# A change to a kernel

A Trainium2 kernel in raw Bass. Each change is traced through the code before it is run; then its result is given, and at the end why.

## The inputs

From the reference program:

~~~python
kernel_name = 'mk_hybrid_d4_jaxref_r8_e2a317'
~~~

The reference program's inputs, by name, type and shape:

~~~text
L0_attn_a_x: float32 [4, 512, 128]
L0_attn_a_rms1_w: float32 [128]
L0_attn_a_rms2_w: float32 [128]
L0_attn_a_in_proj_w: float32 [512, 128]
L0_attn_a_conv_w: float32 [256, 4]
L0_attn_a_conv_b: float32 [256]
L0_attn_a_x_proj_w: float32 [40, 256]
L0_attn_a_dt_proj_w: float32 [256, 8]
L0_attn_a_dt_proj_b: float32 [256]
L0_attn_a_A_log: float32 [256, 16]
L0_attn_a_D_skip: float32 [256]
L0_attn_a_out_proj_w: float32 [128, 256]
L0_attn_a_fc1_w: float32 [256, 128]
L0_attn_a_fc1_b: float32 [256]
L0_attn_a_fc2_w: float32 [256, 256]
L0_attn_a_fc2_b: float32 [256]
L0_attn_a_fc3_w: float32 [128, 256]
L0_attn_a_fc3_b: float32 [128]
L0_attn_b_Wq: float32 [128, 128]
L0_attn_b_bq: float32 [128]
L0_attn_b_Wk: float32 [128, 128]
L0_attn_b_bk: float32 [128]
L0_attn_b_Wv: float32 [128, 128]
L0_attn_b_bv: float32 [128]
L0_attn_b_Wo: float32 [128, 128]
L0_attn_b_bo: float32 [128]
L0_ffn_weight: float32 [128, 128]
L0_ffn_alpha: float32 [1]
L0_ffn_bias: float32 [128]
L1_attn_a_Wq: float32 [128, 128]
L1_attn_a_Wk: float32 [128, 128]
L1_attn_a_Wv: float32 [128, 128]
L1_attn_a_Wo: float32 [128, 128]
L1_attn_a_bo: float32 [128]
L1_attn_b_Wq: float32 [16, 128, 64]
L1_attn_b_Wk: float32 [16, 128, 64]
L1_attn_b_Wv: float32 [16, 128, 64]
L1_attn_b_Wp: float32 [1024, 128]
L1_attn_b_bp: float32 [128]
L1_ffn_k0: bool [256, 512]
L1_ffn_k1: bool [512, 512]
L1_ffn_k2: bool [512, 128]
L1_ffn_s0: float32 []
L1_ffn_s1: float32 []
L1_ffn_s2: float32 []
L2_attn_a_WQ: float32 [128, 128]
L2_attn_a_WK: float32 [128, 128]
L2_attn_a_WV: float32 [128, 128]
L2_attn_b_Wq: float32 [128, 128]
L2_attn_b_bq: float32 [128]
L2_attn_b_Wk: float32 [128, 128]
L2_attn_b_bk: float32 [128]
L2_attn_b_Wv: float32 [128, 128]
L2_attn_b_bv: float32 [128]
L2_attn_b_Wo: float32 [128, 128]
L2_attn_b_bo: float32 [128]
L2_ffn_gate_w: float32 [128, 8]
L2_ffn_gate_b: float32 [8]
L2_ffn_w1: float32 [8, 128, 512]
L2_ffn_b1: float32 [8, 512]
L2_ffn_w2: float32 [8, 512, 128]
L2_ffn_b2: float32 [8, 128]
L3_attn_a_norm_w: float32 [128]
L3_attn_a_norm_b: float32 [128]
L3_attn_a_W_in: float32 [128, 512]
L3_attn_a_conv_w: float32 [256, 4]
L3_attn_a_conv_b: float32 [256]
L3_attn_a_x_proj_w: float32 [256, 33]
L3_attn_a_dt_w: float32 [256]
L3_attn_a_dt_b: float32 [256]
L3_attn_a_A_log: float32 [256, 16]
L3_attn_a_D: float32 [256]
L3_attn_a_W_out: float32 [256, 128]
L3_attn_b_Wq: float32 [128, 128]
L3_attn_b_bq: float32 [128]
L3_attn_b_Wk: float32 [128, 128]
L3_attn_b_bk: float32 [128]
L3_attn_b_Wv: float32 [128, 128]
L3_attn_b_bv: float32 [128]
L3_attn_b_W1: float32 [128, 128]
L3_attn_b_b1: float32 [128]
L3_attn_b_W2: float32 [128, 16]
L3_attn_b_b2: float32 [16]
L3_ffn_w_gate: int32 [384, 128]
L3_ffn_w_up: int32 [384, 128]
L3_ffn_w_down: int32 [128, 384]
~~~

## The kernel

This version passes the check below. Parts that the changes do not touch are left out, as marked.

~~~python
from contextlib import ExitStack
import concourse.bass as bass
from concourse import mybir
P = 128
BATCH = 4
T = 512
NB = 2
H = 16
DH = P // H
KT = T // P
DI = 2 * P
NS = 16
# ... lines 13 to 15 left out
HE = 64
# ... lines 17 to 30 left out
    def w(self, name, a=0, n=None):
        rows, c0, width = self.cols[name]
        return self.weights[0:rows, c0 + a:c0 + a + (width - a if n is None else n)]
# ... lines 34 to 61 left out
class Norm:
    def __init__(self, st, mean_bank, var_bank, out=None):
        self.g, self.mb, self.vb = st.g, mean_bank, var_bank
        self.out = out if out is not None else st.g.xn
# ... lines 66 to 72 left out
        self.done = st.sem("ln_done")
    def tensor(self, pe):
        g = self.g
        for b in range(NB):
            pe.matmul(g.ps[:, self.mb[b], :], g.w("centre"), g.xs[:, b, :], start=True, stop=True).then_inc(self.centred, 1)
# ... lines 78 to 80 left out
    def scalar(self, act):
# ... lines 82 to 86 left out
        for b in range(NB):
# ... lines 88 to 90 left out
            act.activation(self.sq[:, b, :], self.sq[:, b, :], ACT.Exp, scale=-0.5).then_inc(self.rstd, 1)
    def vector(self, dve):
        g = self.g
        for b in range(NB):
            dve.wait_ge(self.rstd, b + 1)
            dve.tensor_tensor(self.out[:, b, :], g.ps[:, self.mb[b], :], self.sq[:, b, :], ALU.mult).then_inc(self.done, 1)
def prepare(g, wd, boold, intd):
    nc = g.nc
    with Stage(g, "prep") as st:
# ... lines 100 to 110 left out
        with nc.Block() as block:
# ... lines 112 to 158 left out
            def _(act):
# ... lines 160 to 163 left out
                act.activation(g.A[:, :, :], g.A[:, :, :], ACT.Copy, scale=-1.0).then_inc(a_ready, 1)
def load_x(g, x_dram, i):
    with Stage(g, "load") as st:
        landed = st.sem("landed")
        with g.nc.Block() as block:
            @block.sync
            def _(sp):
                st.clear_spent(sp)
                sp.sem_clear(g.stored)
                sp.dma_start(g.xs[:, :, :], x_dram[bass.ds(i * NB, NB), :, :].rearrange("b p t -> p b t")).then_inc(landed, 16)
                sp.wait_ge(landed, 16)
def store_x(g, out_dram, i):
    with Stage(g, "store") as st:
        with g.nc.Block() as block:
            @block.sync
            def _(sp):
                st.clear_spent(sp)
                sp.dma_start(out_dram[bass.ds(i * NB, NB), :, :].rearrange("b p t -> p b t"), g.xs[:, :, :]).then_inc(g.stored, 16)
                sp.wait_ge(g.stored, 16)
def ternary_ffn(g, name):
    with Stage(g, name) as st:
        ln = Norm(st, (0, 1), (2, 3))
        out_ready, added = st.sem("out_ready"), st.sem("added")
        with g.nc.Block() as block:
# ... lines 188 to 191 left out
            def _(pe):
                ln.tensor(pe)
                for b in range(NB):
                    pe.wait_ge(ln.done, b + 1)
                    pe.matmul(g.ps[:, 4 + b, :], g.tern[:, :], g.xn[:, b, :], start=True, stop=True).then_inc(out_ready, 1)
# ... lines 197 to 200 left out
            def _(dve):
                ln.vector(dve)
                for b in range(NB):
                    dve.wait_ge(out_ready, b + 1)
                    dve.scalar_tensor_tensor(out=g.xs[:, b, :], in0=g.ps[:, 4 + b, :], scalar=g.w("f0_b"), in1=g.xs[:, b, :],
                                             op0=ALU.add, op1=ALU.add).then_inc(added, 1)
def connection_ffn(g, name):
    w0, w1, w2 = g.conn[:, 0:FF], g.conn[:, FF:FF + FT * FF], g.conn[:, FF + FT * FF:]
    with Stage(g, name) as st:
        ln = Norm(st, (0, 4), (1, 5))
        h = st.sb("h", [P, NB, FT, T])
        hidden, relu, out_ready, added = st.sem("hidden"), st.sem("relu"), st.sem("out_ready"), st.sem("added")
        with g.nc.Block() as block:
# ... lines 214 to 217 left out
            def _(pe):
                ln.tensor(pe)
                for b in range(NB):
                    pe.wait_ge(ln.done, b + 1)
                    for f in range(FT):
                        mm = pe.matmul(g.ps[:, 4 * b + f, :], w0[:, f * P:(f + 1) * P], g.xn[:, b, :], start=True, stop=True)
# ... lines 224 to 237 left out
            def _(act):
                ln.scalar(act)
                for layer in range(2):
                    for b in range(NB):
                        act.wait_ge(hidden, layer * NB + b + 1)
                        act.activation(h[:, b, :, :], g.ps[:, 4 * b:4 * b + FT, :], ACT.Relu, scale=g.s2x[:, layer:layer + 1]).then_inc(relu, 1)
            @block.vector
            def _(dve):
                ln.vector(dve)
                for b in range(NB):
                    dve.wait_ge(out_ready, b + 1)
                    dve.scalar_tensor_tensor(out=g.xs[:, b, :], in0=g.ps[:, 4 * b, :], scalar=g.w("f1_s", 2, 1), in1=g.xs[:, b, :],
                                             op0=ALU.mult, op1=ALU.add).then_inc(added, 1)
def gated_ffn(g, name):
    NH = HID // P
    wg, wu, wd = g.gated[:, 0:HID], g.gated[:, HID:2 * HID], g.gated[:, 2 * HID:]
    with Stage(g, name) as st:
        ln = Norm(st, (0, 4), (1, 5))
# ... lines 256 to 258 left out
        with g.nc.Block() as block:
# ... lines 260 to 263 left out
            def _(pe):
                ln.tensor(pe)
                for b in range(NB):
                    pe.wait_ge(ln.done, b + 1)
                    for f in range(NH):
                        mm = pe.matmul(g.ps[:, 4 * b + f, :], wg[:, f * P:(f + 1) * P], g.xn[:, b, :], start=True, stop=True)
                    mm.then_inc(gate_ready, 1)
                for b in range(NB):
                    pe.wait_ge(half, b + 1)
                    for f in range(NH):
                        mm = pe.matmul(g.ps[:, 4 * b + f, :], wu[:, f * P:(f + 1) * P], g.xn[:, b, :], start=True, stop=True)
# ... lines 275 to 281 left out
            def _(act):
                ln.scalar(act)
                for b in range(NB):
                    act.wait_ge(gate_ready, b + 1)
                    act.activation(th[:, b, :, :], g.ps[:, 4 * b:4 * b + NH, :], ACT.Tanh, scale=0.5).then_inc(tanh_ready, 1)
            @block.vector
            def _(dve):
# ... lines 289 to 298 left out
                for b in range(NB):
                    dve.wait_ge(out_ready, b + 1)
                    dve.tensor_tensor(g.xs[:, b, :], g.xs[:, b, :], g.ps[:, 4 * b + 3, :], ALU.add).then_inc(added, 1)
def expert_ffn(g, name):
    NT = NB * KT
    with Stage(g, name) as st:
        ln = Norm(st, (4, 5), (6, 7))
# ... lines 306 to 322 left out
        with g.nc.Block() as block:
# ... lines 324 to 331 left out
            def _(pe):
                ln.tensor(pe)
                for b in range(NB):
                    pe.wait_ge(ln.done, b + 1)
                    for t in range(KT):
                        mm = pe.matmul(gate[:, b * KT + t, :], g.xn[:, b, t * P:(t + 1) * P], g.w("e2_gw"), start=True, stop=True)
                mm.then_inc(gate_ready, 1)
                def hidden_products(n):
# ... lines 340 to 342 left out
                    for f in range(FT):
                        if n >= 1:
                            pe.wait_ge(relu, (n - 1) * FT + f + 1)
                        elif f == 0:
                            pe.wait_ge(picks, 1)
                        pe.matmul(g.ps[:, f, :], w1[:, e, f * P:(f + 1) * P], g.xn[:, b, :], start=True, stop=True).then_inc(hidden, 1)
# ... lines 349 to 371 left out
            def _(act):
# ... lines 373 to 381 left out
                for n in range(steps):
                    act.wait_ge(spread, n + 1)
                    act.activation(masks[:, n // E, n % E, :], g.ps[:, 4 + n % 2, :], ACT.Copy).then_inc(mask_in, 1)
# ... lines 385 to 418 left out
            def _(pool):
                pool.wait_ge(ln.done, NB)
                for n in range(steps):
# ... lines 422 to 425 left out
                    pool.tensor_tensor(g.xs[:, b, :], g.xs[:, b, :], part[:, n % 2, :], ALU.add).then_inc(added, 1)
def single_head_attention(g, name):
    scale = P ** -0.5
    with Stage(g, name) as st:
        ln = Norm(st, (0, 1), (2, 3))
# ... lines 431 to 440 left out
        proj, proj_in = st.sem("proj"), st.sem("proj_in")
# ... lines 442 to 444 left out
        with g.nc.Block() as block:
# ... lines 446 to 449 left out
            def _(pe):
                ln.tensor(pe)
                for b in range(NB):
                    at = 4 - 4 * b
                    pe.wait_ge(ln.done, b + 1)
                    pe.matmul(g.ps[:, at, :], g.w("s2_wq"), g.xn[:, b, :], start=True, stop=True).then_inc(proj, 1)
                    pe.matmul(g.ps[:, at + 1, :], g.w("s2_wk"), g.xn[:, b, :], start=True, stop=True).then_inc(proj, 1)
                    for t in range(KT):
                        mm = pe.matmul(g.ps[:, at + 2, t * P:(t + 1) * P], g.xn[:, b, t * P:(t + 1) * P], g.w("s2_wv"), start=True, stop=True)
                    mm.then_inc(proj, 1)
                pe.wait_ge(proj_in, 3 * NB)
                def scores(n):
                    b, t = n // KT, n % KT
                    if n >= 2:
                        pe.wait_ge(scaled, n - 1)
                    pe.matmul(g.ps[:, n % 2, 0:(t + 1) * P], q[:, b, t * P:(t + 1) * P], k[:, b, 0:(t + 1) * P],
                              start=True, stop=True).then_inc(score, 1)
                scores(0)
                for n in range(NB * KT):
                    b, t = n // KT, n % KT
                    if n + 1 < NB * KT:
                        scores(n + 1)
# ... lines 472 to 482 left out
            def _(act):
                ln.scalar(act)
                for b in range(NB):
                    at = 4 - 4 * b
                    act.wait_ge(proj, 3 * b + 3)
                    act.activation(q[:, b, :], g.ps[:, at, :], ACT.Copy).then_inc(proj_in, 1)
                    act.activation(k[:, b, :], g.ps[:, at + 1, :], ACT.Copy).then_inc(proj_in, 1)
                    act.activation(v[:, b, :, :], g.ps[:, at + 2, :].rearrange("p (t c) -> p t c", c=P), ACT.Copy).then_inc(proj_in, 1)
                for n in range(NB * KT):
# ... lines 492 to 497 left out
                    if n >= 1:
# ... lines 499 to 502 left out
                        act.activation(prt[:, (n - 1) % 2, 0:w, :], g.ps[:, 2 + (n - 1) % 2, 0:w * P].rearrange("p (t c) -> p t c", c=P),
                                       ACT.Copy).then_inc(turned_in, 1)
# ... lines 505 to 507 left out
                act.activation(prt[:, (n - 1) % 2, :, :], g.ps[:, 2 + (n - 1) % 2, :].rearrange("p (t c) -> p t c", c=P),
                               ACT.Copy).then_inc(turned_in, 1)
            @block.vector
            def _(dve):
                ln.vector(dve)
                for n in range(NB * KT):
# ... lines 514 to 518 left out
                    dve.tensor_scalar(s[:, n % 2, 0:w], g.ps[:, n % 2, 0:w], scale, None, ALU.mult).then_inc(scaled, 1)
# ... lines 520 to 534 left out
                for b in range(NB):
                    dve.wait_ge(out_ready, (b + 1) * KT)
                    dve.tensor_tensor(g.xs[:, b, :], g.xs[:, b, :], g.ps[:, 4 + b, :], ALU.add).then_inc(added, 1)
def linear_attention(g, name):
    NT = NB * KT
    BY_DVE = 4
    with Stage(g, name) as st:
        ln = Norm(st, (0, 1), (2, 3))
# ... lines 543 to 549 left out
        at = st.sb("at", [P, 2, H, P])
# ... lines 551 to 553 left out
        proj, low, ex, feat, v_ready = (st.sem(n) for n in ("proj", "low", "ex", "feat", "v_ready"))
# ... lines 555 to 558 left out
        with g.nc.Block() as block:
# ... lines 560 to 563 left out
            def _(pe):
                ln.tensor(pe)
                def project_qk(b, bank):
                    pe.matmul(g.ps[:, bank, :], g.w("l1_wq"), g.xn[:, b, :], start=True, stop=True).then_inc(proj, 1)
                    pe.matmul(g.ps[:, bank + 1, :], g.w("l1_wk"), g.xn[:, b, :], start=True, stop=True).then_inc(proj, 1)
                def project_kv(b, bank):
                    for j, wt in enumerate(("l1_wk", "l1_wv")):
                        for t in range(KT):
                            mm = pe.matmul(g.ps[:, bank + j, t * P:(t + 1) * P], g.xn[:, b, t * P:(t + 1) * P], g.w(wt), start=True, stop=True)
                        mm.then_inc(proj, 1)
# ... lines 574 to 593 left out
                pe.wait_ge(ln.done, 1)
                project_qk(0, 4)
                project_kv(0, 6)
                pe.wait_ge(ln.done, NB)
# ... lines 598 to 605 left out
                for i in range(NT):
# ... lines 607 to 626 left out
                    for c in range(4):
                        for r in range(4):
                            mm = pe.matmul(dst[32 * r:32 * r + 32, :], vpad[:, i, 4 * r + c, :], at[:, i % 2, 4 * r + c, :],
# ... lines 630 to 652 left out
            def _(act):
                ln.scalar(act)
                def exponent(b, j, bank):
                    act.wait_ge(proj, 4 * b + j + 1)
                    if b > 0:
                        act.wait_ge(feat, 3 * (b - 1) + j + 1)
                    act.activation(e[:, j, :], g.ps[:, bank, :], ACT.Relu, scale=-1.0).then_inc(low, 1)
                    act.wait_ge(low, 3 * b + j + 1)
                    act.activation(e[:, j, :], e[:, j, :], ACT.Exp, scale=-1.0).then_inc(ex, 1)
                def take_v(b, bank):
                    act.wait_ge(proj, 4 * b + 4)
                    act.activation(v[:, b, :, :], g.ps[:, bank, :].rearrange("p (t c) -> p t c", c=P), ACT.Copy).then_inc(v_ready, 1)
# ... lines 665 to 667 left out
                def take_scores(i):
# ... lines 669 to 671 left out
                    for r in range(BY_DVE, 4):
                        ins = act.activation(at[:, i % 2, 4 * r:4 * r + 4, :], g.ps[:, 4 + r, :].rearrange("p (r c) -> p r c", c=P), ACT.Copy)
# ... lines 674 to 691 left out
            def _(pool):
# ... lines 693 to 703 left out
                for i in range(NT):
                    if BY_DVE < 4:
                        pool.wait_ge(att_copy, i + 1)
                        part = at[:, i % 2, 4 * BY_DVE:H, :]
# ... lines 708 to 715 left out
            def _(dve):
                ln.vector(dve)
                def feature(b, j, bank):
                    out = (q[:, b, :], k[:, b, :], kt[:, b, :, :].rearrange("p t c -> p (t c)"))[j]
                    dve.wait_ge(ex, 3 * b + j + 1)
                    dve.scalar_tensor_tensor(out=out, in0=g.ps[:, bank, :], scalar=0.0, in1=e[:, j, :], op0=ALU.max, op1=ALU.add).then_inc(feat, 1)
# ... lines 722 to 745 left out
                for i in range(NT):
# ... lines 747 to 749 left out
                    for r in range(BY_DVE):
                        ins = dve.tensor_tensor(at[:, i % 2, 4 * r:4 * r + 4, :], g.ps[:, 4 + r, :].rearrange("p (r c) -> p r c", c=P),
# ... lines 752 to 766 left out
                    if i == 6:
                        dve.wait_ge(out_ready, 1)
                        dve.scalar_tensor_tensor(out=g.xs[:, 0, :], in0=g.ps[:, 0, :], scalar=g.w("l1_bo"), in1=g.xs[:, 0, :],
# ... lines 770 to 772 left out
                dve.scalar_tensor_tensor(out=g.xs[:, 1, :], in0=g.ps[:, 1, :], scalar=g.w("l1_bo"), in1=g.xs[:, 1, :],
                                         op0=ALU.add, op1=ALU.add).then_inc(added, 1)
def mamba(g, name, w, variant):
# ... lines 776 to 779 left out
    B_ROW, C_ROW, SUM, DECAY = 0, 1, 2, 4
# ... lines 781 to 788 left out
    with st:
        ln = Norm(st, (0, 1), (2, 3))
# ... lines 791 to 815 left out
        def decay_banks(n):
            at = DECAY + 2 * (n % 2)
            return g.ps[:, at:at + 2, :]
# ... lines 819 to 823 left out
        with g.nc.Block() as block:
# ... lines 825 to 937 left out
            def _(act):
# ... lines 939 to 942 left out
                for b in range(NB):
# ... lines 944 to 946 left out
                    act.activation(y[:, b, 1, :], ln.sq[:, b, :], ACT.Exp, scale=-1.0).then_inc(inv_var, 1)
                    act.activation(y[:, b, 0, :], ln.sq[:, b, :], ACT.Exp, scale=-0.5).then_inc(ln.rstd, 1)
                for b in range(NB):
# ... lines 950 to 952 left out
                    act.activation(y[:, b, 1, :], y[:, b, 1, :], ACT.Exp, scale=-0.5).then_inc(again_r, 1)
# ... lines 954 to 956 left out
                def tanh_z(b):
                    act.wait_ge(z, b + 1)
                    act.activation(gate[:, b, :, :], g.ps[:, GATE[b]:GATE[b] + 2, :], ACT.Tanh, scale=0.5).then_inc(z_tanh, 1)
                def take_x(b):
                    act.wait_ge(xp, b + 1)
                    act.activation(dbc[:, b, :], g.ps[0:KP, XP[b], :], ACT.Copy).then_inc(xp_in, 1)
# ... lines 963 to 966 left out
                def dt_decay(b):
                    act.wait_ge(dt_abs, 2 * b + 2)
                    act.activation(du[:, b, :, :], du[:, b, :, :], ACT.Exp, scale=-1.0).then_inc(dt_exp, 1)
# ... lines 970 to 972 left out
                def decays(n):
# ... lines 974 to 980 left out
                    for k in range(2):
                        ins = act.activation(decay_banks(n)[:, k, 1:], dt[:, b, k, 1:], ACT.Exp, scale=g.A[:, variant, k * NS + s:k * NS + s + 1])
                    ins.then_inc(decay, 1)
                def take_b(n):
# ... lines 985 to 987 left out
                    act.activation(bs[:, n % DEEP, :], g.ps[:, B_ROW, :], ACT.Copy).then_inc(b_in, 1)
                def take_c(n):
# ... lines 990 to 992 left out
                    act.activation(cs[:, by_pool(n) % 2, :], g.ps[:, C_ROW, :], ACT.Copy).then_inc(c_in, 1)
# ... lines 994 to 1025 left out
                if variant == 0:
# ... lines 1027 to 1029 left out
                    for b in range(NB):
# ... lines 1031 to 1033 left out
                        act.activation(ln.sq[:, b, :], ln.sq[:, b, :], ACT.Exp, scale=-0.5).then_inc(rms_r, 1)
# ... lines 1035 to 1040 left out
            def _(pool):
# ... lines 1042 to 1058 left out
                def split_rows(part):
# ... lines 1060 to 1065 left out
                    elif part == 1:
# ... lines 1067 to 1094 left out
            def _(dve):
                for b in range(NB):
# ... lines 1097 to 1099 left out
                    dve.tensor_tensor(g.xn[:, b, :], g.ps[:, ln.mb[b], :], y[:, b, 0, :], ALU.mult).then_inc(ln.done, 1)
                for b in range(NB):
                    dve.wait_ge(again_r, b + 1)
                    dve.wait_ge(ln.done, b + 1)
                    dst = xin[:, b, 3:3 + T]
                    ins = dve.scalar_tensor_tensor(out=dst, in0=g.xn[:, b, :], scalar=g.w(scale_of), in1=y[:, b, 1, :], op0=ALU.mult, op1=ALU.mult)
# ... lines 1106 to 1184 left out
                if variant == 0:
                    for b in range(NB):
                        dve.wait_ge(out_ready, b + 1)
                        dve.tensor_tensor(ln.xc[:, b, :], g.xn[:, b, :], g.ps[:, 4 + b, :], ALU.add).then_inc(added, 1)
                    for b in range(NB):
# ... lines 1190 to 1193 left out
                        dve.tensor_tensor(g.xs[:, b, :], g.xs[:, b, :], ln.xc[:, b, :], ALU.add).then_inc(resid, 1)
                    for b in range(NB):
                        dve.wait_ge(mlp_h, 2 * NB + b + 1)
                        dve.wait_ge(resid, NB)
                        dve.scalar_tensor_tensor(out=g.xs[:, b, :], in0=g.ps[:, 6 + b, :], scalar=g.w("m0_fc3b"), in1=g.xs[:, b, :],
                                                 op0=ALU.add, op1=ALU.add).then_inc(resid, 1)
                else:
                    for b in range(NB):
                        dve.wait_ge(out_ready, b + 1)
                        dve.tensor_tensor(ln.sq[:, b, :], g.xn[:, b, :], g.ps[:, 4 + b, :], ALU.add).then_inc(added, 1)
                        dve.wait_ge(added, b + 1)
                        dve.tensor_tensor(g.xs[:, b, :], g.xs[:, b, :], ln.sq[:, b, :], ALU.add).then_inc(resid, 1)
# ... lines 1206 to 1210 left out
def narrow_attention(g, name, w, causal, scale):
    LEAD = 33 if causal else 28
    LAG = 4 if causal else 3
    UN = NB * 4
    SLOTS = 8 * UN
# ... lines 1216 to 1220 left out
    HALF = P // 2
    ONES_PAIR = 1.0 + 0x3F80 / 2.0 ** 23
    with Stage(g, name) as st:
        ln = Norm(st, (4, 5), (6, 7))
# ... lines 1225 to 1232 left out
        mx = st.sb("mx", [P, UN, 16])
# ... lines 1234 to 1237 left out
        att = g.xn[:, 0, :].rearrange("p (t n x) -> p t n x", n=8, x=16)
        def at(c):
            return ln.sq[:, c, :] if c < 2 else v[:, c - 2, :, :].rearrange("p t c -> p (t c)")
        proj, proj_in, v_in, zero, ones_put, vpad_ready, att_zero = (
            st.sem(n) for n in ("proj", "proj_in", "v_in", "zero", "ones_put", "vpad_ready", "att_zero"))
# ... lines 1243 to 1247 left out
        score, prob, masked, pv, copied, inverse, scaled, at_ready, added = (
            st.sem(n) for n in ("score", "prob", "masked", "pv", "copied", "inverse", "scaled", "at_ready", "added"))
# ... lines 1250 to 1252 left out
        def tops_before(s):
            return min(17 * UN, LEAD + -(-17 * s // 8))
# ... lines 1255 to 1265 left out
        with g.nc.Block() as block:
            @block.sync
            def _(sp):
# ... lines 1269 to 1291 left out
                for u in range(UN):
                    send_max(u)
                    if u + AHEAD < UN:
# ... lines 1295 to 1305 left out
            def _(pe):
                ln.tensor(pe)
                for b in range(NB):
                    pe.wait_ge(ln.done, b + 1)
                    qb, kb, vb = ((0, 1, 2), (3, 6, 7))[b]
                    pe.matmul(g.ps[:, qb, :], g.w(w + "_wq"), g.xn[:, b, :], start=True, stop=True)
                    pe.matmul(g.ps[:, kb, :], g.w(w + "_wk"), g.xn[:, b, :], start=True, stop=True).then_inc(proj, 1)
                    for t in range(KT):
                        mm = pe.matmul(g.ps[:, vb, t * P:(t + 1) * P], g.xn[:, b, t * P:(t + 1) * P], g.w(w + "_wv"), start=True, stop=True)
                    mm.then_inc(proj, 1)
# ... lines 1316 to 1319 left out
                def top_scores(e, a):
                    u, n = a // 17, a % 17
                    b, i, bank = u // 4, u % 4, next_bank(e)
                    if n == 16:
                        pe.wait_ge(top_in, e)
                        pe.transpose(g.ps[0:16, bank, 0:P], mx[:, u, :], g.w("ident")).then_inc(top, 1)
# ... lines 1326 to 1330 left out
                    pe.matmul(g.ps[:, bank, 0:span(t)], qs[r:r + HALF, b, 2 * i + c, t * P:(t + 1) * P],
                              ks[r:r + HALF, b, 2 * i + c, 0:span(t)], start=True, stop=True).then_inc(top, 1)
                def scores(s):
                    u, kt, half = s // 8, s // 2 % 4, s % 2
                    b, i, q0 = u // 4, u % 4, first(s // 2 % 4)
                    if kt == 0 and half == 0:
                        pe.wait_ge(m_rows, 64 * (u + 1))
                    if s >= 2:
                        pe.wait_ge(prob, s - 1)
                    for x in range(2):
                        r, bank = HALF * x, 2 * (s % 2) + x
                        mm = pe.matmul(g.ps[:, bank, q0:T], ks[r:r + HALF, b, 2 * i + half, kt * P:(kt + 1) * P],
                                       qs[r:r + HALF, b, 2 * i + half, q0:T], start=True, stop=True)
                    mm.then_inc(score, 1)
# ... lines 1345 to 1359 left out
                def turn(e, c):
                    bank = next_bank(e)
                    pe.wait_ge(copied, c + 1)
                    for t in range(KT):
                        mm = pe.transpose(g.ps[:, bank, t * P:(t + 1) * P], acc[:, c % 2, t * P:(t + 1) * P], g.w("ident"))
                    mm.then_inc(top, 1)
                def turn_back(e, c):
                    bank = next_bank(e)
                    pe.wait_ge(scaled, c + 1)
                    for t in range(KT):
                        mm = pe.transpose(g.ps[:, bank, t * P:(t + 1) * P], att[:, t, :, :].rearrange("p n x -> p (n x)"), g.w("ident"))
                    mm.then_inc(top, 1)
                def output(e, b):
                    bank = next_bank(e)
                    pe.wait_ge(at_ready, 2 * b + 2)
                    for c in range(2):
                        mm = pe.matmul(g.ps[:, bank, :], g.w(w + "_wo", c * P, P), at(2 * b + c), start=(c == 0), stop=(c == 1))
                    mm.then_inc(top, 1)
                pe.wait_ge(proj_in, 2 * NB)
# ... lines 1379 to 1381 left out
                for s in range(SLOTS):
                    scores(s)
# ... lines 1384 to 1398 left out
                for n in range((SLOTS - 1 - LAG) // 2 + 1, 4 * UN):
# ... lines 1400 to 1404 left out
            def _(act):
                ln.scalar(act)
                for b in range(NB):
                    act.wait_ge(proj, 2 * b + 2)
                    act.activation(v[:, b, :, :], g.ps[:, (2, 7)[b], :].rearrange("p (t c) -> p t c", c=P), ACT.Copy).then_inc(v_in, 1)
# ... lines 1410 to 1417 left out
                def copy_sums(c):
# ... lines 1419 to 1422 left out
                    act.activation(acc[:, c % 2, :], g.ps[:, 7, :], ACT.Copy).then_inc(copied, 1)
# ... lines 1424 to 1433 left out
            def _(pool):
# ... lines 1435 to 1443 left out
                pool.wait_ge(proj, 2 * NB)
                pool.memset(g.xn[:, 0, :], 0.0).then_inc(att_zero, 1)
# ... lines 1446 to 1450 left out
                pool.wait_ge(proj_in, 2 * NB)
# ... lines 1452 to 1472 left out
                if causal:
                    zero_fill = pool.to_reg(0.0)
                    cut_max(1)
                    for s in range(SLOTS):
                        drop_future(s)
                        if s % 8 == 7 and s // 8 + 2 < UN:
                            cut_max(s // 8 + 2)
                else:
                    for u in range(1, UN):
                        cut_max(u)
            @block.vector
            def _(dve):
                ln.vector(dve)
                def take(b):
                    dve.wait_ge(proj, 2 * b + 1)
                    dve.wait_ge(ln.done, NB)
                    qb, kb = ((0, 1), (3, 6))[b]
                    dve.tensor_scalar(val[b][:, 0, :], g.ps[:, qb, :], g.w(w + "_bq"), scale, ALU.add, ALU.mult).then_inc(proj_in, 1)
                    dve.tensor_scalar(val[b][:, 1, :], g.ps[:, kb, :], g.w(w + "_bk"), None, ALU.add).then_inc(proj_in, 1)
                take(0)
                dve.wait_ge(proj_in, 2)
# ... lines 1494 to 1499 left out
                take(1)
                def maxima(e, a):
                    u, n, bank = a // 17, a % 17, 4 + e % 3
                    dve.wait_ge(top, e + 1)
                    if n < 16:
                        col, t = 8 * (n % 2) + n // 2, n // 2 % 4
                        if causal:
                            dve.tensor_tensor_reduce(unmasked[:, e % 3, 0:span(t)], g.ps[:, bank, 0:span(t)], g.w("causal_row", T - span(t)), 1.0, -3e38,
                                                     ALU.add, ALU.max, mx[:, u, col:col + 1]).then_inc(top_in, 1)
                        else:
                            dve.tensor_reduce(mx[:, u, col:col + 1], g.ps[:, bank, 0:T], AX.X, ALU.max).then_inc(top_in, 1)
                        return
                    if u >= 2:
                        dve.wait_ge(m_lo, u - 1)
                    dve.tensor_scalar(mt[:, u % 2, :], g.ps[0:16, bank, 0:P], -1.0, None, ALU.mult).then_inc(top_in, 1)
                    dve.wait_ge(top_in, e + 1)
                    dve.sem_inc(max_in, 1)
                def divide(e, c):
                    rows = g.ps[:, 4 + e % 3, :].rearrange("p (t n x) -> p t n x", n=8, x=16)
                    dve.wait_ge(top, e + 1)
                    dve.reciprocal(inv[:, :, :], rows[:, :, :, DH]).then_inc(inverse, 1)
                    dve.wait_ge(inverse, c + 1)
                    dve.wait_ge(att_zero, 1)
                    dve.tensor_tensor(att[:, :, :, 0:DH], rows[:, :, :, 0:DH], bcast(inv[:, :, :], 3, DH), ALU.mult).then_inc(scaled, 1)
                    dve.wait_ge(scaled, c + 1)
                    dve.sem_inc(top_in, 1)
                def take_at(e, c):
                    dve.wait_ge(top, e + 1)
                    dve.wait_ge(cut_pool, PARTS)
                    dve.wait_ge(vpad_ready, 2 * NB)
                    dve.tensor_scalar(at(c), g.ps[:, 4 + e % 3, :], g.w(w + "_bv", c % 2, 1), None, ALU.add).then_inc(at_ready, 1)
                    dve.wait_ge(at_ready, c + 1)
                    dve.sem_inc(top_in, 1)
                def output(e, b):
                    dve.wait_ge(top, e + 1)
                    dve.scalar_tensor_tensor(out=g.xs[:, b, :], in0=g.ps[:, 4 + e % 3, :], scalar=g.w(w + "_bo"), in1=g.xs[:, b, :],
                                             op0=ALU.add, op1=ALU.add).then_inc(top_in, 1)
                for a in range(LEAD):
                    maxima(a, a)
                e = LEAD
                for s in range(SLOTS):
                    for a in range(tops_before(s), tops_before(s + 1)):
                        maxima(e, a)
                        e += 1
                    c = (s - TURN) // 16
                    if s == TURN + 16 * c and c >= 0:
                        divide(e, c)
                        e += 1
                    if s == TURN + 2 + 16 * c and c >= 0:
                        take_at(e, c)
                        e += 1
                    if s == TURN + 4 + 16 * c and c >= 0 and c % 2 == 1:
                        output(e, c // 2)
                        e += 1
                divide(e, 2 * NB - 1)
                take_at(e + 1, 2 * NB - 1)
                output(e + 2, NB - 1)
                dve.wait_ge(top_in, e + 3)
def wide_attention(g, name):
    PAIRS = H // 2
    UN = NB * PAIRS
    STEPS = UN * KT
    scale = HE ** -0.5
    with Stage(g, name) as st:
        ln = Norm(st, (0, 2), (1, 3))
        q = st.sb("q", [P, 3, T])
        k = st.sb("k", [P, 3, T])
        v = st.sb("v", [P, 4, KT, P])
        pr = st.sb("pr", [P, 2, 2, T])
        prt = st.sb("prt", [P, 2, 2, KT, T])
        m = st.sb("m", [P, 2, 2])
        mneg = st.sb("mneg", [P, 2, 2])
        total = st.sb("total", [P, 2, KT, 2])
        inv = st.sb("inv", [P, 2, KT, 2])
        invb = st.sb("invb", [P, T])
        at = st.sb("at", [P, 2, PAIRS, T])
        proj, proj_in, score, max_raw, max_in, prob, turned, turned_dve, turned_act = (
# ... lines 1577 to 1583 stand in the diff
                st.clear_spent(sp)
            @block.tensor
            def _(pe):
# ... lines 1587 to 1600 stand in the diff
                    if t == 0:
                        pe.wait_ge(proj_in, 3 * u + 2)
                    if s >= 2:
                        pe.wait_ge(prob, 2 * (s - 1))
                    for h in range(2):
                        mm = pe.matmul(g.ps[:, 2 * (s % 2) + h, :], q[HE * h:HE * h + HE, u % 3, t * P:(t + 1) * P],
                                       k[HE * h:HE * h + HE, u % 3, :], start=True, stop=True)
                    mm.then_inc(score, 1)
                def turn(s):
                    for h in range(2):
# ... lines 1611 to 1616 stand in the diff
                def products(u, j):
# ... lines 1618 to 1624 stand in the diff
                        mm = pe.matmul(g.ps[HE * h:HE * h + HE, PV, :], v[:, u % 4, j, HE * h:HE * h + HE], prt[:, u % 2, h, j, :],
                                       start=(j == 0), stop=(j == KT - 1), skip_group_check=True)
                    if j == KT - 1:
                        mm.then_inc(pv, 1)
                def denominators(u):
                    pe.wait_ge(inverse, u + 1)
                    pe.wait_ge(proj_in, min(3 * (u + 3), 3 * UN))
                    for t in range(KT):
                        for h in range(2):
                            mm = pe.matmul(g.ps[HE * h:HE * h + HE, SMALL, t * P:(t + 1) * P], widen(inv[:, u % 2, t, h:h + 1], HE), g.w("ident"),
# ... lines 1635 to 1654 stand in the diff
                        denominators(u - 1)
                        if u % PAIRS == 1 and u > 1:
                            output(u // PAIRS - 1)
                    if t >= 1 and u + 2 < UN:
                        if t == 1 and u > 1 and u % PAIRS == 1:
                            pe.wait_ge(added, u // PAIRS)
                        project(u + 2, t - 1)
                    turn(s)
                denominators(UN - 1)
                for j in range(KT):
                    products(UN - 1, j)
                output(NB - 1)
            @block.scalar
            def _(act):
                ln.scalar(act)
                def take(u, j):
                    act.wait_ge(proj, 3 * u + j + 1)
# ... lines 1672 to 1682 stand in the diff
                    if t == 0 and u >= 2:
                        act.wait_ge(inverse, u - 1)
                    for h in range(2):
                        if s >= 2:
                            act.wait_ge(turned, 2 * (s - 2) + h + 1)
                        act.activation(pr[:, s % 2, h, :], g.ps[:, 2 * (s % 2) + h, :], ACT.Exp, bias=mneg[:, s % 2, h:h + 1],
                                       accum_out=total[:, u % 2, t, h:h + 1]).then_inc(prob, 1)
                def take_spread(u):
                    act.wait_ge(spread, u + 1)
# ... lines 1692 to 1701 stand in the diff
                        exps(s + 1)
                    if t == 0 and u >= 1:
                        take_spread(u - 1)
                    if t >= 1 and u + 2 < UN:
                        take(u + 2, t - 1)
                    act.wait_ge(turned, 2 * s + 2)
                    if t == 0 and u >= 2:
                        act.wait_ge(pv, u - 1)
                    act.activation(prt[:, u % 2, 1, :, t * P:(t + 1) * P], g.ps[:, 5, :].rearrange("p (j c) -> p j c", c=P), ACT.Copy).then_inc(turned_act, 1)
                take_spread(UN - 1)
            @block.vector
            def _(dve):
                ln.vector(dve)
                def maxima(s):
                    dve.wait_ge(score, s + 1)
                    if s >= 2:
                        dve.wait_ge(prob, 2 * (s - 1))
                    dve.tensor_reduce(m[:, s % 2, :], g.ps[:, 2 * (s % 2):2 * (s % 2) + 2, :], AX.X, ALU.max).then_inc(max_raw, 1)
                    dve.wait_ge(max_raw, s + 1)
                    dve.tensor_scalar(mneg[:, s % 2, :], m[:, s % 2, :], -1.0, None, ALU.mult).then_inc(max_in, 1)
                def normalise(u):
                    dve.wait_ge(spread_in, u + 1)
                    dve.wait_ge(pv, u + 1)
# ... lines 1725 to 1731 stand in the diff
                    u, t = s // KT, s % KT
                    if s + 1 < STEPS:
                        maxima(s + 1)
                    if t == 0 and u > 1 and u % PAIRS == 1:
                        output(u // PAIRS - 1)
                    dve.wait_ge(turned, 2 * s + 1)
                    if t == 0 and u >= 2:
                        dve.wait_ge(pv, u - 1)
                    dve.tensor_copy(prt[:, u % 2, 0, :, t * P:(t + 1) * P], g.ps[:, 4, :].rearrange("p (j c) -> p j c", c=P)).then_inc(turned_dve, 1)
                    if t == 3:
                        dve.wait_ge(prob, 2 * s + 2)
                        if u >= 2:
                            dve.wait_ge(spread, u - 1)
                        dve.reciprocal(inv[:, u % 2, :, :], total[:, u % 2, :, :]).then_inc(inverse, 1)
                        if u >= 1:
                            normalise(u - 1)
                normalise(UN - 1)
                output(NB - 1)
def relu_attention(g, name):
    UN = NB * 4
    XS = 2 * NB
    AFTER = 5
    with Stage(g, name) as st:
        ln = Norm(st, (0, 1), (2, 3))
        xm = st.sb("xm", [P, NB, T])
        mean = st.sb("mean", [P, NB, 2])
        rows = st.sb("rows", [P, 2, KT, P])
        rt = st.sb("rt", [P, 2, T])
        hid = st.sb("hid", [P, 2, T])
        z = st.sb("z", [P, XS, T])
        sums = st.sb("sums", [P, XS, 3])
        var = st.sb("var", [P, NB])
        std = st.sb("std", [P, NB])
        rest = st.sb("rest", [P, NB, T])
        zc = st.sb("zc", [P, NB, T], BF16)
        row = st.sb("row", [H, NB, T])
        zk = st.sb("zk", [P, NB, KT, H])
        v = st.sb("v", [P, NB, KT, P])
        vpad = st.sb("vpad", [P, NB, KT, H, 32])
        qb = st.sb("qb", [P, 2, 4, T])
        re = st.sb("re", [P, 3, 4, T])
        acc = st.sb("acc", [P, 2, T])
        mean_sum, mean_in, xm_in, raw_rows, rows_in, raw_v, v_in, ones_put, zero, vpad_ready = (
            st.sem(n) for n in ("mean_sum", "mean_in", "xm_in", "raw_rows", "rows_in", "raw_v", "v_in", "ones_put", "zero", "vpad_ready"))
        turned, turned_in, hidden, hid_in, zraw, z_in, z_mean, z_c, z_sq, z_var, z_log, z_std, z_ready, q_ready = (
            st.sem(n) for n in ("turned", "turned_in", "hidden", "hid_in", "zraw", "z_in", "z_mean", "z_c", "z_sq", "z_var", "z_log", "z_std", "z_ready", "q_ready"))
        k_sum, row_in, hi, rest1, mid, rest2, lo, zk_turned, zk_in = (
            st.sem(n) for n in ("k_sum", "row_in", "hi", "rest1", "mid", "rest2", "lo", "zk_turned", "zk_in"))
        spread_q, qb_in, relu_dve, relu_act, pv, copied, norm_sum, natural = (
            st.sem(n) for n in ("spread_q", "qb_in", "relu_dve", "relu_act", "pv", "copied", "norm_sum", "natural"))
        norm_max, norm_log, norm_guess, newton, norm_inv, done, added = (
            st.sem(n) for n in ("norm_max", "norm_log", "norm_guess", "newton", "norm_inv", "done", "added"))
        def split_q(eng, ready, b):
            src = z[:, 2 * b, :]
            eng.wait_ge(ready, 1 + 2 * b)
            eng.tensor_copy(zc[:, b, :], src).then_inc(hi, 1)
            eng.wait_ge(hi, b + 1)
            eng.tensor_tensor(rest[64:128, b, :], src[64:128, :], zc[64:128, b, :], ALU.subtract).then_inc(rest1, 1)
            eng.wait_ge(rest1, b + 1)
            eng.tensor_copy(zc[64:128, b, :], rest[64:128, b, :]).then_inc(mid, 1)
            eng.wait_ge(mid, b + 1)
            eng.tensor_tensor(rest[96:128, b, :], rest[96:128, b, :], zc[96:128, b, :], ALU.subtract).then_inc(rest2, 1)
            eng.wait_ge(rest2, b + 1)
            eng.tensor_copy(zc[96:128, b, :], rest[96:128, b, :]).then_inc(lo, 1)
        with g.nc.Block() as block:
            @block.sync
            def _(sp):
                st.clear_spent(sp)
            @block.tensor
            def _(pe):
                ln.tensor(pe)
                def make_rows(x):
                    b, wt = x // 2, g.w(("r3_wq", "r3_wk")[x % 2]).rearrange("e (t c f) -> e t c f", c=4, f=DH)
                    pe.wait_ge(ln.done, b + 1)
                    if x >= 2:
                        pe.wait_ge(rows_in, x - 1)
                    for s in range(16):
                        for c in range(4):
                            dst = g.ps[32 * c:32 * c + 32, 4 + x % 2, :].rearrange("p (t s f) -> p t s f", s=16, f=DH)[:, :, s, :]
                            mm = pe.matmul(dst, g.xn[:, b, s:T:16], wt[:, :, c, :], start=True, stop=True, skip_group_check=True)
# ... lines 1812 to 1829 left out
                def scores(x):
                    pe.wait_ge(hid_in, x + 1)
                    if x == 1:
                        pe.wait_ge(z_in, 1)
                    pe.matmul(g.ps[:, 7 if x < 2 else 2 + x, :], g.w("r3_w2"), hid[:, x % 2, :], start=True, stop=True).then_inc(zraw, 1)
# ... lines 1835 to 1847 left out
                scores(0)
                scores(1)
# ... lines 1850 to 1868 left out
                def finish(b):
# ... lines 1870 to 1873 left out
                    else:
                        pe.wait_ge(norm_max, b)
                        pe.wait_ge(done, b)
# ... lines 1877 to 1885 left out
                for n in range(4 * UN):
                    b, i, t = n // 16, n // 4 % 4, n % 4
                    if n == 2:
                        scores(2)
                        scores(3)
                    if n == 11:
                        turn_keys(1)
                    if t == 2 and n // 4 + 2 < UN:
# ... lines 1894 to 1914 left out
            def _(act):
# ... lines 1916 to 1922 left out
                def take_turned(x):
# ... lines 1924 to 1926 left out
                    act.activation(rt[:, x % 2, :], g.ps[:, x % 2, :], ACT.Copy).then_inc(turned_in, 1)
# ... lines 1928 to 1932 left out
                def inverse_std(b):
                    act.wait_ge(z_var, b + 1)
                    act.activation(var[:, b:b + 1], var[:, b:b + 1], ACT.Ln, scale=0.5 / T, bias=g.w("eps6")).then_inc(z_log, 1)
                    act.wait_ge(z_log, b + 1)
                    act.activation(std[:, b:b + 1], var[:, b:b + 1], ACT.Exp, scale=-0.5).then_inc(z_std, 1)
                def take_keys(b):
                    act.wait_ge(zk_turned, b + 1)
                    act.activation(zk[:, b, :, :], g.ps[:, 7 - 3 * b, 0:KT * H].rearrange("p (t h) -> p t h", h=H), ACT.Copy, scale=-1.0).then_inc(zk_in, 1)
# ... lines 1941 to 1955 left out
                def copy_sums(a):
# ... lines 1957 to 1959 left out
                    act.activation(acc[:, a % 2, :], g.ps[:, 6 + a % 2, :], ACT.Copy).then_inc(copied, 1)
                def take_q(u):
# ... lines 1962 to 1965 left out
                    act.activation(qb[:, u % 2, :, :], g.ps[:, 0:4, :], ACT.Copy).then_inc(qb_in, 1)
                def guess():
# ... lines 1968 to 1970 left out
                    act.activation(ln.xc[:, 1, :], ln.xc[:, 1, :], ACT.Exp, scale=-1.0).then_inc(norm_guess, 1)
                take_q(0)
                for u in range(UN):
                    b, i = u // 4, u % 4
                    act.wait_ge(zk_in, b + 1)
                    if u + 1 < UN:
# ... lines 1977 to 2035 left out
            def _(dve):
                ln.vector(dve)
                def centre(b):
                    dve.wait_ge(ln.done, b + 1)
                    dve.tensor_reduce(mean[:, b, 0:1], g.xn[:, b, :], AX.X, ALU.add).then_inc(mean_sum, 1)
# ... lines 2041 to 2043 left out
                    dve.tensor_scalar(xm[:, b, :], g.xn[:, b, :], mean[:, b, 1:2], None, ALU.subtract).then_inc(xm_in, 1)
# ... lines 2045 to 2079 left out
                def normalise(b):
# ... lines 2081 to 2085 left out
                    dve.tensor_tensor(ln.sq[:, b, :], g.ps[:, 5, :], ln.xc[:, 1, :], ALU.mult).then_inc(done, 1)
                    dve.wait_ge(done, b + 1)
                    dve.tensor_tensor(g.xs[:, b, :], g.xs[:, b, :], ln.sq[:, b, :], ALU.add).then_inc(added, 1)
                split_q(dve, q_ready, 0)
                dve.wait_ge(zk_in, 1)
                for u in range(UN):
# ... lines 2092 to 2110 left out
def network(nc, x_dram, wd, experts, boold, intd, out_dram, cols):
    ctx = ExitStack()
    with ctx:
# ... lines 2114 to 2123 left out
        g.xs = sb("xs", [P, NB, T])
        g.xn = sb("xn", [P, NB, T])
        g.ps = ctx.enter_context(nc.psum_tensor("ps", [P, 8, T], F32))
# ... lines 2127 to 2155 left out
def _pack(inp):
# ... lines 2157 to 2242 left out
    for n in "qkv":
        put(f"w1_w{n}", a(f"L1_attn_b_W{n}").transpose(1, 0, 2).reshape(128, 1024))
    put("w1_wp", a("L1_attn_b_Wp").reshape(64, 8, 2, 128).transpose(2, 0, 1, 3).reshape(128, 1024))
    put("w1_bp", col(a("L1_attn_b_bp")))
# ... lines 2247 to 2275 left out
    cols, at = {}, 0
    for name, m in parts:
        cols[name] = (m.shape[0], at, m.shape[1])
        at += m.shape[1]
    blob = np.zeros((128, at), f)
# ... lines 2281 to 2299 left out
~~~

## The check

Each version is built for the chip and then run in the instruction-level simulator with its race detector on. The run must end, and the outputs must be finite and agree with the reference within bounds. A version can fail by a data race, a semaphore race, a deadlock, NaN or inf, wrong values, a read of memory that it has not written, or a refusal by the build. The simulator fills memory that was never written with NaN and refuses most reads of bytes that still belong to an earlier tile. The race detector takes semaphore waits and drains, with what follows from them, as order. Queue order serves between TensorE's matmuls and transposes, except in the row-tile case below; on another engine it does not order a compute instruction's write after an earlier compute instruction's read, whatever the distance. It also counts as data races, when nothing orders them, two engines on one PSUM bank and 32-partition quadrant, reads included; two matmuls from different row tiles of one tiling mode into one bank and quadrant; and two Pool instructions in which different Q7 cores both read or both write the same 16 partitions, the cores being counted from each operand's start partition. A wait on an engine's compute instruction covers its earlier compute instructions. Most reads of SBUF or PSUM bytes last written under another tensor's name are refused, padding included.

## Change 1, to the kernel above

~~~diff
--- before.py
+++ after.py
@@ -1577,7 +1577,10 @@
             st.sem(n) for n in ("proj", "proj_in", "score", "max_raw", "max_in", "prob", "turned", "turned_dve", "turned_act"))
         inverse, spread, spread_in, pv, at_ready, out_ready, added = (
             st.sem(n) for n in ("inverse", "spread", "spread_in", "pv", "at_ready", "out_ready", "added"))
-        SMALL, PV = 6, 7
+        SMALL, PV, LAST = 6, 7, 4
+        OPENING = (SMALL, PV, 4, 5, SMALL, PV)
+        def proj_bank(u, j):
+            return OPENING[3 * u + j] if u < 2 else SMALL
         with g.nc.Block() as block:
             @block.sync
             def _(sp):
@@ -1587,14 +1590,18 @@
                 ln.tensor(pe)
                 def project(u, j):
                     b, p = u // PAIRS, u % PAIRS
-                    pe.wait_ge(proj_in, 3 * u + j)
+                    at_bank = proj_bank(u, j)
+                    if u >= 2:
+                        pe.wait_ge(proj_in, 3 * u + j)
+                    elif u == 1 and j >= 1:
+                        pe.wait_ge(proj_in, j)
                     if u >= 3 and j == 0:
                         pe.wait_ge(spread_in, u - 2)
                     if j < 2:
-                        pe.matmul(g.ps[:, SMALL, :], g.w("w1_w" + "kq"[j], p * P, P), g.xn[:, b, :], start=True, stop=True).then_inc(proj, 1)
+                        pe.matmul(g.ps[:, at_bank, :], g.w("w1_w" + "kq"[j], p * P, P), g.xn[:, b, :], start=True, stop=True).then_inc(proj, 1)
                         return
                     for t in range(KT):
-                        mm = pe.matmul(g.ps[:, SMALL, t * P:(t + 1) * P], g.xn[:, b, t * P:(t + 1) * P], g.w("w1_wv", p * P, P), start=True, stop=True)
+                        mm = pe.matmul(g.ps[:, at_bank, t * P:(t + 1) * P], g.xn[:, b, t * P:(t + 1) * P], g.w("w1_wv", p * P, P), start=True, stop=True)
                     mm.then_inc(proj, 1)
                 def scores(s):
                     u, t = s // KT, s % KT
@@ -1611,6 +1618,8 @@
                         pe.wait_ge(prob, 2 * s + h + 1)
                         if s >= 1:
                             pe.wait_ge((turned_dve, turned_act)[h], s)
+                        else:
+                            pe.wait_ge(proj_in, 3 + h)
                         for j in range(KT):
                             mm = pe.transpose(g.ps[:, 4 + h, j * P:(j + 1) * P], pr[:, s % 2, h, j * P:(j + 1) * P], g.w("ident"))
                         mm.then_inc(turned, 1)
@@ -1618,7 +1627,7 @@
                     if j == 0:
                         pe.wait_ge(turned_dve, KT * (u + 1))
                         pe.wait_ge(turned_act, KT * (u + 1))
-                        pe.wait_ge(proj_in, 3 * u + 3)
+                        pe.wait_ge(proj_in, 3 * u + 3 if u else 6)
                         if u >= 1:
                             pe.wait_ge(at_ready, u)
                     for h in range(2):
@@ -1635,20 +1644,32 @@
                                            start=True, stop=True, skip_group_check=True)
                     mm.then_inc(spread, 1)
                 def output(b):
-                    pe.wait_ge(at_ready, PAIRS * (b + 1))
-                    pe.wait_ge(spread_in, min(PAIRS * (b + 1) + 1, UN))
+                    bank = SMALL
+                    if b == NB - 1:
+                        bank = LAST
+                        pe.wait_ge(turned_dve, STEPS)
+                        pe.wait_ge(at_ready, UN - 1)
+                    else:
+                        pe.wait_ge(at_ready, PAIRS * (b + 1))
+                        pe.wait_ge(spread_in, PAIRS * (b + 1) + 1)
                     for p in range(PAIRS):
-                        mm = pe.matmul(g.ps[:, SMALL, :], g.w("w1_wp", p * P, P), at[:, b % 2, p, :], start=(p == 0), stop=(p == PAIRS - 1))
+                        if b == NB - 1 and p == PAIRS - 1:
+                            pe.wait_ge(at_ready, UN)
+                        mm = pe.matmul(g.ps[:, bank, :], g.w("w1_wp", p * P, P), at[:, b % 2, p, :], start=(p == 0), stop=(p == PAIRS - 1))
                     mm.then_inc(out_ready, 1)
-                pe.wait_ge(ln.done, NB)
-                for u in range(2):
-                    for j in range(3):
-                        project(u, j)
+                pe.wait_ge(ln.done, 1)
+                for j in range(3):
+                    project(0, j)
                 scores(0)
+                project(1, 0)
                 for s in range(STEPS):
                     u, t = s // KT, s % KT
                     if s + 1 < STEPS:
                         scores(s + 1)
+                    if s == 0:
+                        project(1, 1)
+                        project(1, 2)
+                        pe.wait_ge(ln.done, NB)
                     if u >= 1:
                         products(u - 1, t)
                     if t == 0 and u >= 1:
@@ -1672,11 +1693,11 @@
                     if j == 2:
                         if u >= 4:
                             act.wait_ge(pv, u - 3)
-                        act.activation(v[:, u % 4, :, :], g.ps[:, SMALL, :].rearrange("p (t c) -> p t c", c=P), ACT.Copy).then_inc(proj_in, 1)
+                        act.activation(v[:, u % 4, :, :], g.ps[:, proj_bank(u, j), :].rearrange("p (t c) -> p t c", c=P), ACT.Copy).then_inc(proj_in, 1)
                         return
                     if u >= 3:
                         act.wait_ge(score, KT * (u - 2))
-                    act.activation((k, q)[j][:, u % 3, :], g.ps[:, SMALL, :], ACT.Copy, scale=scale if j else 1.0).then_inc(proj_in, 1)
+                    act.activation((k, q)[j][:, u % 3, :], g.ps[:, proj_bank(u, j), :], ACT.Copy, scale=scale if j else 1.0).then_inc(proj_in, 1)
                 def exps(s):
                     u, t = s // KT, s % KT
                     act.wait_ge(max_in, s + 1)
@@ -1692,10 +1713,12 @@
                     if u >= 1:
                         act.wait_ge(at_ready, u)
                     act.activation(invb[:, :], g.ps[:, SMALL, :], ACT.Copy).then_inc(spread_in, 1)
-                for u in range(2):
-                    for j in range(3):
-                        take(u, j)
+                for j in range(3):
+                    take(0, j)
+                take(1, 0)
                 exps(0)
+                take(1, 1)
+                take(1, 2)
                 for s in range(STEPS):
                     u, t = s // KT, s % KT
                     if s + 1 < STEPS:
@@ -1725,7 +1748,7 @@
                     dve.tensor_tensor(at[:, u // PAIRS % 2, u % PAIRS, :], g.ps[:, PV, :], invb[:, :], ALU.mult).then_inc(at_ready, 1)
                 def output(b):
                     dve.wait_ge(out_ready, b + 1)
-                    dve.scalar_tensor_tensor(out=g.xs[:, b, :], in0=g.ps[:, SMALL, :], scalar=g.w("w1_bp"), in1=g.xs[:, b, :],
+                    dve.scalar_tensor_tensor(out=g.xs[:, b, :], in0=g.ps[:, LAST if b == NB - 1 else SMALL, :], scalar=g.w("w1_bp"), in1=g.xs[:, b, :],
                                              op0=ALU.add, op1=ALU.add).then_inc(added, 1)
                 maxima(0)
                 for s in range(STEPS):
~~~

### Trace

1. The hunks in order.
 - Bank table: `OPENING = (SMALL, PV, 4, 5, SMALL, PV)` gives banks 6, 7, 4 to unit 0 and 5, 6, 7 to unit 1. Later units keep bank 6. `LAST` is 4.
 - `project`: the bank comes from `proj_bank`, and the `proj_in` waits change for u < 2.
 - `turn`: at s = 0 it now waits for `proj_in` 3 + h.
 - `products`: at u = 0 it waits for `proj_in` 6.
 - PE `output`: the last batch uses bank 4, with waits on `turned_dve` and `at_ready`.
 - PE order: `ln.done` 1, project(0, 0..2), scores(0), project(1, 0). In trip s = 0 come scores(1), project(1, 1), project(1, 2) and only then `pe.wait_ge(ln.done, NB)`.
 - ACT `take`: reads the new banks. Its order becomes take(0, 0..2), take(1, 0), exps(0), take(1, 1), take(1, 2).
 - DVE `output`: reads bank 4 for the last batch.

2. Opening banks, unit 0. `Norm(st, (0, 2), (1, 3))` uses mean banks 0 and 2 and variance banks 1 and 3, so 6, 7 and 4 are free of the norm. These three projections read `g.xn[:, 0, :]`. DVE writes that before its first `ln.done`, and `pe.wait_ge(ln.done, 1)` closes the read.

3. Opening banks, unit 1. project(1, 0) writes bank 5, which has no earlier use in the stage, and p = 1, b = 0 still reads xn[:, 0, :]. project(1, 1) writes bank 6, last read by take(0, 0); `pe.wait_ge(proj_in, j)` with j = 1 covers it. project(1, 2) writes bank 7, last read by take(0, 1); j = 2 covers it. Both close.

4. Is the ACT side matched? `proj` rises in the order (0,0), (0,1), (0,2), (1,0), (1,1), (1,2), and `act.wait_ge(proj, 3 * u + j + 1)` takes them in that order. ACT raises `proj_in` in the same order. exps(0) waits for max_in 1, which needs scores(0), already issued ahead of project(1, 0). PE needs only proj_in 1 and 2 for the last two opening projections, so no cycle forms.

5. turn(0): h = 0 writes bank 4, which take(0, 2) read (proj_in 3). h = 1 writes bank 5, which take(1, 0) read (proj_in 4). `pe.wait_ge(proj_in, 3 + h)` gives exactly 3 and 4. products(0, 0) writes bank 7, last read by take(1, 2) (proj_in 6), and the new wait is 6. All close.

6. scores(0) writes banks 0 and 1. Bank 0 is read by the DVE line `g.ps[:, self.mb[b], :]` at b = 0, covered by ln.done 1. Bank 1 feeds the ACT rstd chain of b = 0, which the same DVE instruction waited on. Closed.

7. scores(1) has s = 1, so `g.ps[:, 2 * (s % 2) + h, :]` names banks 2 and 3. What orders it after the norm of b = 1? Its own waits are `if t == 0` (t = 1, skipped) and `if s >= 2` (skipped). After the norm's own matmuls, the waits PE has passed by then are ln.done 1 and, from scores(0), proj_in 2.

8. Bank 3: its reader is the ACT norm code of b = 1, inside `ln.scalar(act)`. That precedes take(0, 0) on ACT, so proj_in 2 covers it. Closed.

9. Bank 2: it holds the centred x of b = 1. DVE reads it in `dve.tensor_tensor(self.out[:, b, :], g.ps[:, self.mb[b], :], self.sq[:, b, :], ALU.mult).then_inc(self.done, 1)` at b = 1, the increment that takes ln.done to 2. PE has waited only for 1. Could the ACT path cover it? proj_in 2 implies ACT has issued rstd 2, but rstd 2 releases the DVE read; it does not follow it. The takes wait only for `proj`, a PE semaphore. The first printed ACT wait on later DVE work is `act.wait_ge(max_in, s + 1)` in exps(0), placed after take(1, 0). PE first depends on that through `prob` in turn(0), after scores(1). Lines 82 to 86 and 88 to 90 of `Norm.scalar` are left out. The printed chain needs only PE and ACT results to make rstd, and nothing printed there points to a wait on done.

10. The wait that used to cover this was `pe.wait_ge(ln.done, NB)` ahead of every projection. The new one stands after scores(1), project(1, 1) and project(1, 2). It still guards xn[:, 1, :], first read by project(8, ·), but comes too late for bank 2. The matmul of scores(1), h = 0, writes all 128 partitions of bank 2 while the DVE read of that bank has no ordering edge to it. The bytes overlap, and the Trainium skill's PSUM page also makes TensorE-write against VectorE-read on one bank and quadrant a collision. The finding is an unordered pair.

11. Could values or a hang appear earlier? If PE wrote first, xn of batch 1 would be wrong, but ACT must finish two projections' copies before scores(1), so the DVE read probably comes first in time. The detector counts missing order, not time.

12. Last output: bank 4 was last read by the DVE `tensor_copy` of turned half 0. `pe.wait_ge(turned_dve, STEPS)` covers it, and PE's own transposes precede it in queue order. p = 7 reads at[:, 1, 7, :] after `pe.wait_ge(at_ready, UN)`; p = 0..6 need UN − 1, which was waited for. DVE reads `LAST` after out_ready 2. No bank-6 access remains there, so dropping the spread_in wait is harmless. For b = 0 the wait is spread_in 9, equal to the old min(9, 16).

13. Later projections: project(2, 0) at s = 1 waits for proj_in 6, so take(1, 1) on bank 6 is over. denominators(0) waits for proj_in 9 as before. No fault is seen.

14. Weighing: the semaphore counts, new banks and last output close. The one open place is scores(1) into bank 2 against the DVE normalisation of batch 1, with only ln.done 1 waited for. The missing edge holds on every schedule, so a data race report on that bank is the expected first failure. The omitted `Norm.scalar` lines are the only doubt.

Verdict before the run: it fails with a data race (chance of passing: 6 in 100).

### Result

The version failed with a data race.

~~~text
PsumBankConflict: PSUM bank conflict (core 0): PE WRITE(ps) and the earlier DVE READ(ps) both use PSUM bank 2, partitions 0-31, and nothing orders them: the earlier instruction is DVE instruction #361 and engine PE is only synchronized with DVE instructions through #360.
Prior Instruction I-6028 : DVE TensorTensor wait:S[L1b_ln_rstd]>=2 out=[dt.float32@xn_set+512:[[1024, 128], [1, 512]]] in=[dt.float32@ps_set+1024:[[4096, 128], [1, 512]], dt.float32@L1b_ln_sq_set+512:[[1024, 128], [1, 512]]] op=AluOpType.mult  update:S[L1b_ln_done]++1
Current Instruction I-3864 :  PE Matmult out=[dt.float32@ps_set+1024:[[4096, 128], [1, 512]]] in=[dt.float32@L1b_k_set:[[1536, 64], [1, 512]], dt.float32@L1b_q_set+128:[[1536, 64], [1, 128]]] start_tensor_calc=True stop_tensor_calc=True tile_size=(64, 128) tile_position=(0, 0) 
~~~

## Trying a fix

Step 9 found it: DVE #361 is the batch 1 normalisation reading bank 2, PE is synchronised only through #360, which raised `ln.done` to 1, and the unordered Matmult is `scores(1)` with h = 0. The repair puts `ln.done` NB before that write; `project(1, 0)` may stay ahead.

~~~diff
--- before.py
+++ after.py
@@ -1663,4 +1663,5 @@
                 scores(0)
                 project(1, 0)
+                pe.wait_ge(ln.done, NB)
                 for s in range(STEPS):
                     u, t = s // KT, s % KT
@@ -1670,5 +1671,4 @@
                         project(1, 1)
                         project(1, 2)
-                        pe.wait_ge(ln.done, NB)
                     if u >= 1:
                         products(u - 1, t)
~~~

The moved wait covers DVE #361 before `scores(1)` writes bank 2, and still precedes the first read of `g.xn[:, 1, :]`. The norm's matmuls are already issued and its printed chain needs no later PE work, so no cycle appears. The opening banks, their `proj_in` counts and the last output are unchanged. What remains is a second fault hidden behind this first report, which the recount of those waits makes unlikely. Chance of passing: 92 in 100.

The patched version passed the check.

The pass confirms that the wait before the loop closes the pair on bank 2 and that no second fault stood behind it in the simulator; the patched version was not run on a chip. It cures the fault with real order. It gives up the overlap of `scores(1)`, `project(1, 1)` and `project(1, 2)` with batch 1's normalisation, while `project(0, ·)`, `scores(0)` and `project(1, 0)` still need only `ln.done` 1.

## Why change 1 failed

The check states the rule: two engines on one PSUM bank and quadrant, reads included, need an ordering edge. Before the change, `pe.wait_ge(ln.done, NB)` stood ahead of every projection and so ahead of all the scores.

A chip would be at risk too. The Trainium skill's PSUM page says that TensorE writing and VectorE reading one bank and quadrant at once raises `PSUM_COLLISION`. How often they meet on a chip was not run.

The trace in hindsight. Steps 7, 9 and 10 decided it, and they hold. The run settles the doubt in step 14 about the left-out `Norm.scalar` lines: they supply no edge for this pair.

Step 8 rests partly on those lines too, for the ACT reader of bank 3. The patched version keeps the new banks, the opening order and the last output in bank 4, so its pass in the simulator agrees with the closures in steps 3 to 5, 12 and 13. It does not test the edge of step 8: in the patched version `ln.done` NB, which follows the second `rstd`, also stands before the write of bank 3.

To carry over. When a wait for all of a normalisation's outputs is lowered or moved later, check every PSUM bank that the later matmuls reuse against the normalisation's own reads, besides the output tile that the wait seems to guard.
